# A change to a kernel

A Trainium2 kernel in Tile for eight cores. Each change is traced through the code before it is run; then its result is given, and at the end why.

## The inputs

From the reference program:

~~~python
kernel_name = 'mk_seq_postln_d1_jaxref_r4_711e97'
~~~

The reference program's inputs, by name, type and shape, before any split over the cores:

~~~text
L0_attn_x: bfloat16 [2, 2048, 256]
L0_attn_Wq: bfloat16 [256, 512]
L0_attn_Wk: bfloat16 [256, 512]
L0_attn_Wv: bfloat16 [256, 256]
L0_attn_Wo: bfloat16 [256, 256]
L0_attn_lambda_q1: bfloat16 [16]
L0_attn_lambda_k1: bfloat16 [16]
L0_attn_lambda_q2: bfloat16 [16]
L0_attn_lambda_k2: bfloat16 [16]
L0_attn_gamma: bfloat16 [256]
L0_attn_beta: bfloat16 [256]
L0_ffn_rn_g: bfloat16 [256]
L0_ffn_rn_b: bfloat16 [256]
L0_ffn_router_w: bfloat16 [8, 256]
L0_ffn_router_b: bfloat16 [8]
L0_ffn_ln_g: bfloat16 [8, 256]
L0_ffn_ln_b: bfloat16 [8, 256]
L0_ffn_w1: bfloat16 [8, 256, 1024]
L0_ffn_b1: bfloat16 [8, 1024]
L0_ffn_w2: bfloat16 [8, 1024, 256]
L0_ffn_b2: bfloat16 [8, 256]
~~~

## The kernel

This version passes the check below.

~~~python
import math
import numpy as np
import concourse.bass as bass
import concourse.tile as tile
from concourse import mybir
F32 = mybir.dt.float32
BF = mybir.dt.bfloat16
I32 = mybir.dt.int32
U32 = mybir.dt.uint32
ALU = mybir.AluOpType
ACT = mybir.ActivationFunctionType
AX = mybir.AxisListType
PSUM = bass.MemoryType.PSUM
N_CORES = 8
B, S, D, H, E, I = 2, 2048, 256, 16, 8, 1024
HD = 16
QN = 512
NB = 4
KT = 16
CH = 3
EPS = 1e-5
LAMBDA_INIT = 0.8 - 0.6 * math.exp(-0.3 * 11)
def input_shard_spec():
    return {"L0_attn_x": ("core_a", None, None)}
def kernel(tc: tile.TileContext, ins: dict, outs: list) -> None:
    nc = tc.nc
    x = ins["L0_attn_x"]
    out = outs[0]
    g = {k.replace("L0_attn_", "").replace("L0_ffn_", ""): v for k, v in ins.items()}
    mask_np = np.zeros((128, 2), np.float32)
    for p in range(128):
        mask_np[p, (p // 16) % 2] = 1.0
    mask_d = nc.inline_tensor(mask_np, name="mask_c")
    sel_np = np.zeros((E, E, 128), np.float32)
    for e in range(E):
        sel_np[e, e, :] = 1.0 / 256.0
    sel_d = nc.inline_tensor(sel_np, name="sel_c")
    ind_np = np.zeros((128, 8), np.float32)
    for p in range(128):
        ind_np[p, p // 16] = 1.0
    ind_d = nc.inline_tensor(ind_np, name="ind_c")
    iota_d = nc.inline_tensor(np.tile(np.arange(8, dtype=np.float32), (128, 1)), name="iota_c")
    from contextlib import ExitStack
    with ExitStack() as st:
        cp = st.enter_context(tc.tile_pool(name="const", bufs=1))
        wp = st.enter_context(tc.tile_pool(name="work", bufs=2))
        pp = st.enter_context(tc.tile_pool(name="probs", bufs=4))
        psb = st.enter_context(tc.tile_pool(name="psb", bufs=1, space=PSUM))
        psa = st.enter_context(tc.tile_pool(name="psa", bufs=1, space=PSUM))
        psm = st.enter_context(tc.tile_pool(name="psm", bufs=1, space=PSUM))
        early = ExitStack()
        ep = early.enter_context(tc.tile_pool(name="early", bufs=1))
        ew = early.enter_context(tc.tile_pool(name="earlyw", bufs=4))
        bigc = [0]
        BANK = 2048
        def big(nm):
            o = bigc[0] % 2 * CH
            bigc[0] += 1
            return psb.tile([128, CH * 512], F32, name=nm, tag=f"big{o}", offset=o * BANK)
        def small(nm, nb):
            o = bigc[0] % 2 * CH
            if nb == 1:
                o += 2
            return psb.tile([128, nb * 512], F32, name=nm, tag=f"sm{o}", offset=o * BANK)
        def misc(shape, dt=F32, nm="misc"):
            return psm.tile(shape, dt, name=nm, tag="misc")
        def load_w(nm, cols, eng, pool):
            t = pool.tile([128, 2, cols], BF, name="w_" + nm)
            eng.dma_start(out=t[:], in_=g[nm][:, :].rearrange("(k p) c -> p k c", p=128))
            return t
        wk = load_w("Wk", 512, nc.scalar, ep)
        mask = cp.tile([128, 2], F32, name="mask")
        nc.scalar.dma_start(out=mask[:], in_=mask_d[:, :])
        wz = cp.tile([128, 512], BF, name="wz")
        nc.vector.memset(wz[:], 0.5)
        pid = nc.sync.partition_id()
        xg = []
        for j in range(4):
            t = ep.tile([128, 4, D], BF, name=f"xg{j}")
            off = ((pid + j) % 4) * 512
            nc.sync.dma_start(out=t[:], in_=x[0, bass.ds(off, 512), :].rearrange("(t p) d -> p t d", p=128))
            xg.append(t)
            if j == 0:
                wq = load_w("Wq", 512, nc.sync, ep)
                wv = load_w("Wv", 256, nc.sync, ep)
        identf = cp.tile([128, 128], F32, name="identf")
        nc.gpsimd.memset(identf[:], 0.0)
        nc.gpsimd.affine_select(out=identf[:], in_=identf[:], pattern=[[-1, 128]], compare_op=ALU.not_equal, fill=1.0, base=0, channel_multiplier=1)
        ident = cp.tile([128, 128], BF, name="ident")
        nc.vector.tensor_copy(out=ident[:], in_=identf[:])
        V = [cp.tile([128, 4, H, HD + 1], BF, name=f"v{j}") for j in range(4)]
        for j in range(4):
            nc.gpsimd.memset(V[j][:, :, :, HD:HD + 1], 1.0)
        ones = cp.tile([128, 128], BF, name="ones")
        nc.gpsimd.memset(ones[:], 1.0)
        nhalf = cp.tile([128, 2], F32, name="nhalf")
        nc.gpsimd.memset(nhalf[:], -0.5)
        econ = cp.tile([128, 1], F32, name="econ")
        nc.gpsimd.memset(econ[:], math.e)
        lam_in = cp.tile([128, 4, HD], BF, name="lam_in")
        for i, nm in enumerate(["lambda_q1", "lambda_k1", "lambda_q2", "lambda_k2"]):
            nc.sync.dma_start(out=lam_in[:, i, :], in_=g[nm][None, :].broadcast_to([128, HD]))
        ind = cp.tile([128, 8], BF, name="ind")
        nc.gpsimd.dma_start(out=ind[:], in_=ind_d[:, :])
        bet = cp.tile([128, D], BF, name="bet")
        nc.sync.dma_start(out=bet[:], in_=g["beta"][None, :].broadcast_to([128, D]))
        prm = cp.tile([32, D], BF, name="prm")
        nc.gpsimd.memset(prm[:], 0.0)
        nc.sync.dma_start(out=prm[0:8, :], in_=g["ln_g"][:, :])
        nc.sync.dma_start(out=prm[8:16, :], in_=g["ln_b"][:, :])
        nc.sync.dma_start(out=prm[16:24, :], in_=g["router_w"][:, :])
        nc.sync.dma_start(out=prm[24:25, :], in_=g["rn_g"][None, :])
        nc.sync.dma_start(out=prm[25:26, :], in_=g["rn_b"][None, :])
        gam = cp.tile([128, D], BF, name="gam")
        nc.sync.dma_start(out=gam[:], in_=g["gamma"][None, :].broadcast_to([128, D]))
        rb = cp.tile([128, E], BF, name="rb")
        nc.sync.dma_start(out=rb[:], in_=g["router_b"][None, :].broadcast_to([128, E]))
        wo = load_w("Wo", 256, nc.sync, cp)
        iota = cp.tile([128, 8], F32, name="iota")
        nc.sync.dma_start(out=iota[:], in_=iota_d[:, :])
        b1 = cp.tile([E, I], BF, name="b1")
        nc.sync.dma_start(out=b1[:], in_=g["b1"][:, :])
        sel = cp.tile([E, E, 128], BF, name="sel")
        nc.gpsimd.dma_start(out=sel[:], in_=sel_d[:, :, :])
        b2 = cp.tile([E, D], BF, name="b2")
        nc.sync.dma_start(out=b2[:], in_=g["b2"][:, :])
        w1 = []
        w2 = []
        for e in range(E):
            t = cp.tile([128, 2, I], BF, name=f"w1_{e}")
            nc.sync.dma_start(out=t[:], in_=g["w1"][e].rearrange("(k p) c -> p k c", p=128))
            w1.append(t)
        for e in range(E):
            t = cp.tile([128, 8, D], BF, name=f"w2_{e}")
            nc.sync.dma_start(out=t[:], in_=g["w2"][e].rearrange("(i p) d -> p i d", p=128))
            w2.append(t)
        xT = [ep.tile([128, 2, 512], BF, name=f"xT{j}") for j in range(4)]
        xb = cp.tile([128, NB, D], F32, name="xb")
        KTt = [[cp.tile([128, 512], BF, name=f"kt{m}_{j}") for j in range(4)] for m in range(4)]
        QZ = [cp.tile([128, 2, QN], BF, name=f"qz{m}") for m in range(4)]
        def transpose_x(j, split=False):
            ps = misc([128, 2, 512], BF, "xt_ps")
            for t in range(4):
                for k in range(2):
                    nc.tensor.transpose(ps[:, k, t * 128:(t + 1) * 128], xg[j][:, t, k * 128:(k + 1) * 128], ident[:])
            nc.vector.tensor_copy(out=xT[j][:], in_=ps[:])
        def q_mm(ps, m, c0, c1):
            for k in range(2):
                nc.tensor.matmul(ps, lhsT=wq[:, k, m * 128:(m + 1) * 128], rhs=xT[0][:, k, c0:c1], start=(k == 0), stop=(k == 1))
        def q_proj(m, c0, c1, ps):
            q_mm(ps, m, c0, c1)
            for s in range(2):
                nc.vector.tensor_scalar(out=QZ[m][:, s, c0:c1], in0=ps, scalar1=mask[:, s:s + 1], scalar2=None, op0=ALU.mult)
        def k_proj(ps, m, j, eng=None):
            for k in range(2):
                nc.tensor.matmul(ps, lhsT=wk[:, k, m * 128:(m + 1) * 128], rhs=xT[j][:, k, :], start=(k == 0), stop=(k == 1))
            if eng is None:
                nc.vector.tensor_copy(out=KTt[m][j][:], in_=ps)
            else:
                nc.scalar.copy(out=KTt[m][j][:], in_=ps)
        def v_proj(ps, j, h, act=False):
            for t in range(2):
                for k in range(2):
                    nc.tensor.matmul(ps[:, t * 256:(t + 1) * 256], lhsT=xT[j][:, k, (2 * h + t) * 128:(2 * h + t + 1) * 128], rhs=wv[:, k, :],
                                     start=(k == 0 and t == 0), stop=(k == 1), skip_group_check=True)
            dst = V[j][:, 2 * h:2 * h + 2, :, 0:HD]
            src = ps.rearrange("p (t h d) -> p t h d", t=2, h=H)
            if act:
                nc.scalar.copy(out=dst, in_=src)
            else:
                nc.vector.tensor_copy(out=dst, in_=src)
        ET = mybir.EngineType
        st.enter_context(tc.manual_schedule(engines={ET.PE, ET.Activation, ET.DVE}))
        def warm(ps, n):
            for _ in range(n):
                nc.tensor.matmul(ps, lhsT=wz[:, 0:128], rhs=wz[:], start=True, stop=True, skip_group_check=True)
        wps = psa.tile([128, 512], F32, name="acc")
        warm(wps[:], 9)
        transpose_x(0)
        k_proj(big("k0_ps")[:, 0:512], 0, 0, eng="act")
        q_proj(0, 0, 128, wps[:, 0:128])
        def startup_piece(ci, ps):
            if ci == 0:
                v_proj(ps, 0, 0)
                transpose_x(1)
            elif ci == 1:
                v_proj(ps, 0, 1)
            elif ci == 2:
                k_proj(ps, 0, 1)
                transpose_x(2)
            elif ci == 3:
                v_proj(ps, 1, 0)
            elif ci == 4:
                v_proj(ps, 1, 1)
            elif ci == 5:
                k_proj(ps, 0, 2)
                transpose_x(3)
            elif ci == 6:
                v_proj(ps, 2, 0)
            elif ci == 7:
                v_proj(ps, 2, 1)
            elif ci == 8:
                k_proj(ps, 0, 3)
            elif ci == 9:
                v_proj(ps, 3, 0)
            elif ci == 10:
                v_proj(ps, 3, 1)
            elif ci == 11:
                q_proj(0, 128, 512, ps[:, 0:384])
            elif ci == 12:
                q_proj(1, 0, 512, ps)
        nlam = cp.tile([128, 1], F32, name="nlam")
        def lam_fn():
            prod = wp.tile([128, 2, HD], F32, name="lprod")
            lsum = wp.tile([128, 2], F32, name="lsum")
            lv = lam_in[:].rearrange("p (a b) d -> p a b d", a=2)
            nc.vector.tensor_tensor(out=prod[:], in0=lv[:, :, 0, :], in1=lv[:, :, 1, :], op=ALU.mult)
            nc.vector.tensor_reduce(out=lsum[:], in_=prod[:], axis=AX.X, op=ALU.add)
            nc.scalar.activation(out=lsum[:], in_=lsum[:], func=ACT.Exp)
            nc.vector.tensor_tensor(out=nlam[:], in0=lsum[:, 1:2], in1=lsum[:, 0:1], op=ALU.subtract)
            nc.vector.tensor_scalar(out=nlam[:], in0=nlam[:], scalar1=-LAMBDA_INIT, scalar2=None, op0=ALU.add)
        prmT = cp.tile([128, 2, 32], F32, name="prmT")
        dgb = cp.tile([128, 2, E], F32, name="dgb")
        rwT = cp.tile([128, 2, E], F32, name="rwT")
        rbias = cp.tile([128, E], F32, name="rbias")
        hold = {}
        def prep_params():
            ps = misc([128, 2, 32], BF, "prm_ps")
            for k in range(2):
                nc.tensor.transpose(ps[:, k, :], prm[:, k * 128:(k + 1) * 128], ident[0:32, 0:32])
            nc.vector.tensor_copy(out=prmT[:], in_=ps[:])
            nc.vector.tensor_tensor(out=dgb[:], in0=prmT[:, :, 8:16], in1=prmT[:, :, 0:8], op=ALU.subtract)
            nc.vector.tensor_scalar(out=dgb[:], in0=dgb[:], scalar1=1.0 / 256.0, scalar2=None, op0=ALU.mult)
            for k in range(2):
                nc.vector.tensor_scalar(out=rwT[:, k, :], in0=prmT[:, k, 16:24], scalar1=prmT[:, k, 24:25], scalar2=None, op0=ALU.mult)
            for k in range(2):
                bb = wp.tile([128, 128], F32, name="rnb_b")
                nc.vector.tensor_scalar(out=bb[:], in0=ones[:], scalar1=prmT[:, k, 25:26], scalar2=None, op0=ALU.mult)
                hold["rnb", k] = bb
        def prep_params2():
            ps = misc([128, E], F32, "rb_ps")
            for k in range(2):
                nc.tensor.matmul(ps[:], lhsT=hold["rnb", k][:], rhs=prmT[:, k, 16:24], start=(k == 0), stop=(k == 1))
            nc.vector.tensor_tensor(out=rbias[:], in0=ps[:], in1=rb[:], op=ALU.add)
            for b in range(NB):
                nc.gpsimd.tensor_tensor(out=xb[:, b, :], in0=xg[0][:, b, :], in1=bet[:], op=ALU.add)
        def prep_w1a(e):
            for k in range(2):
                bb = wp.tile([128, 128], BF, name=f"dgb_b{k}")
                nc.vector.tensor_scalar(out=bb[:], in0=ones[:], scalar1=dgb[:, k, e:e + 1], scalar2=None, op0=ALU.mult)
                hold["dgb", e, k] = bb
        def prep_w1(e, h):
            ps = misc([128, 512], F32, "beta_ps")
            for k in range(2):
                bb = hold["dgb", e, k]
                nc.tensor.matmul(ps[:], lhsT=bb[:], rhs=w1[e][:, k, h * 512:(h + 1) * 512], start=(k == 0), stop=False)
            nc.tensor.matmul(ps[:], lhsT=sel[:, e, :], rhs=b1[:, h * 512:(h + 1) * 512], start=False, stop=True)
            for k in range(2):
                sl = w1[e][:, k, h * 512:(h + 1) * 512]
                nc.vector.scalar_tensor_tensor(out=sl, in0=sl, scalar=prmT[:, k, e:e + 1], in1=ps[:], op0=ALU.mult, op1=ALU.add)
        def rsqrt(v, n):
            y = wp.tile([128, n], F32, name=f"rs_o{n}")
            nc.gpsimd.tensor_tensor(out=y[:], in0=v, in1=nhalf[:, 0:n], op=ALU.pow)
            return y[:]
        def stats(src):
            s6 = wp.tile([128, 6], F32, name="bn6")
            mv = wp.tile([128, 2], F32, name="bn2")
            nc.vector.bn_stats(out=s6[:], in_=src)
            nc.vector.bn_aggr(out=mv[:], in_=s6[:])
            return mv
        asb = [cp.tile([128, D], BF, name=f"asb{b}") for b in range(NB)]
        def finalize(b, m, acc):
            asv = wp.tile([128, 136], F32, name="asv")
            nc.vector.tensor_copy(out=asv[:], in_=acc[:, 0:136])
            av = asv[:].rearrange("p (u c) -> p u c", u=8)
            rec = wp.tile([128, 4, 2], F32, name="rec")
            nc.vector.reciprocal(out=rec[:].rearrange("p a b -> p (a b)"), in_=av[:, :, HD])
            nc.vector.tensor_scalar(out=rec[:, :, 1], in0=rec[:, :, 1], scalar1=nlam[:, 0:1], scalar2=None, op0=ALU.mult)
            tmp = wp.tile([128, 4, 2, HD], F32, name="atmp")
            nc.vector.tensor_tensor(out=tmp[:].rearrange("p a b d -> p (a b) d"), in0=av[:, :, 0:HD],
                                    in1=rec[:].rearrange("p a b -> p (a b)").unsqueeze(2).broadcast_to([128, 8, HD]), op=ALU.mult)
            nc.vector.tensor_tensor(out=asb[b][:, m * 64:(m + 1) * 64].rearrange("p (a d) -> p a d", a=4),
                                    in0=tmp[:, :, 0, :], in1=tmp[:, :, 1, :], op=ALU.add)
        GROUPS = [(0, 1), (2,), (3,)]
        GOF = {0: (0, 0), 1: (0, 1), 2: (1, 0), 3: (2, 0)}
        xnT = [cp.tile([128, 2, 128 * len(gr)], BF, name=f"xnT{i}") for i, gr in enumerate(GROUPS)]
        comb = [cp.tile([128, E], F32, name=f"comb{b}") for b in range(NB)]
        yac = [cp.tile([128, D], F32, name=f"yac{b}") for b in range(NB)]
        yout = [cp.tile([128, D], BF, name=f"yout{b}") for b in range(NB)]
        aslow = [cp.tile([128, D], BF, name=f"aslow{b}") for b in range(NB)]
        for b in range(NB):
            nc.gpsimd.memset(aslow[b][:], 0.0)
        red = cp.tile([8, 4, 8], F32, name="red")
        flag = cp.tile([128, 1], I32, name="flag")
        LIM = (4.0 * 60.0) ** 2
        def g_sq(m, j):
            srcs = [KTt[m][j][:]] if j < 4 else [QZ[m][:, s, :] for s in range(2)]
            for i, src in enumerate(srcs):
                sq = ew.tile([128, 512], BF, name="ksq")
                nc.gpsimd.tensor_tensor(out=sq[:], in0=src, in1=src, op=ALU.mult)
                hold["sq", m, j, i] = sq
        def g_sq2(m, j):
            ps = misc([8, 512], F32, "sq_ps")
            n = 1 if j < 4 else 2
            for i in range(n):
                nc.tensor.matmul(ps[:], lhsT=ind[:], rhs=hold["sq", m, j, i][:], start=(i == 0), stop=(i == n - 1))
            nc.vector.tensor_reduce(out=red[:, m, j:j + 1], in_=ps[:], axis=AX.X, op=ALU.max)
        def g_flag():
            bd = wp.tile([8, 4], F32, name="g_bd")
            nc.vector.tensor_reduce(out=bd[:], in_=red[:, :, 0:4], axis=AX.X, op=ALU.max)
            nc.vector.tensor_tensor(out=bd[:], in0=bd[:], in1=red[:, :, 4], op=ALU.mult)
            nc.vector.tensor_scalar(out=bd[:], in0=bd[:], scalar1=LIM, scalar2=None, op0=ALU.is_le)
            ok = wp.tile([8, 1], F32, name="g_ok")
            nc.vector.tensor_reduce(out=ok[:], in_=bd[:], axis=AX.X, op=ALU.min)
            nc.vector.tensor_scalar(out=ok[:], in0=ok[:], scalar1=-1.0, scalar2=1.0, op0=ALU.mult, op1=ALU.add)
            un = wp.tile([8, 128], BF, name="g_un")
            nc.vector.tensor_scalar(out=un[:], in0=ones[0:8, :], scalar1=ok[:, 0:1], scalar2=None, op0=ALU.mult)
            ps = misc([128, 1], F32, "fl_ps")
            nc.tensor.matmul(ps[:], lhsT=un[:], rhs=ones[0:8, 0:1], start=True, stop=True)
            nc.vector.tensor_copy(out=flag[:], in_=ps[:])
        def slow_head(ps, pt, b, m, hh, s, t0):
            rows = slice(32 * hh, 32 * hh + 32)
            h = m * 4 + hh
            qs = QZ[m][rows, s, b * 128:(b + 1) * 128]
            mx = wp.tile([128, 4], F32, name="sl_mx")
            for j in range(4):
                nc.tensor.matmul(ps[:, 0:512], lhsT=qs, rhs=KTt[m][j][rows, :], start=True, stop=True)
                nc.vector.tensor_reduce(out=mx[:, j:j + 1], in_=ps[:, 0:512], axis=AX.X, op=ALU.max)
            nm = wp.tile([128, 1], F32, name="sl_nm")
            nc.vector.tensor_reduce(out=nm[:], in_=mx[:], axis=AX.X, op=ALU.max)
            nc.vector.tensor_scalar(out=nm[:], in0=nm[:], scalar1=-0.25, scalar2=None, op0=ALU.mult)
            o = ps[:, 1024:1024 + HD + 1]
            for j in range(4):
                nc.tensor.matmul(ps[:, 0:512], lhsT=qs, rhs=KTt[m][j][rows, :], start=True, stop=True)
                p = wp.tile([128, 512], BF, name="sl_p")
                nc.scalar.activation(out=p[:], in_=ps[:, 0:512], func=ACT.Exp, scale=0.25, bias=nm[:, 0:1])
                for t in range(4):
                    nc.tensor.transpose(pt[:, t * 128:(t + 1) * 128], p[:, t * 128:(t + 1) * 128], ident[:])
                pT = wp.tile([128, 512], BF, name="sl_pT")
                nc.vector.tensor_copy(out=pT[:], in_=pt[:])
                for t in range(4):
                    nc.tensor.matmul(o, lhsT=pT[:, t * 128:(t + 1) * 128], rhs=V[j][:, t, h, :], start=(j == 0 and t == 0), stop=(j == 3 and t == 3))
            r = wp.tile([128, 1], F32, name="sl_r")
            nc.vector.reciprocal(out=r[:], in_=ps[:, 1024 + HD:1024 + HD + 1])
            if s == 0:
                nc.vector.tensor_scalar(out=t0[:], in0=ps[:, 1024:1024 + HD], scalar1=r[:, 0:1], scalar2=None, op0=ALU.mult)
            else:
                nc.vector.tensor_scalar(out=r[:], in0=r[:], scalar1=nlam[:, 0:1], scalar2=None, op0=ALU.mult)
                nc.vector.scalar_tensor_tensor(out=aslow[b][:, h * HD:(h + 1) * HD], in0=ps[:, 1024:1024 + HD], scalar=r[:, 0:1], in1=t0[:],
                                               op0=ALU.mult, op1=ALU.add)
        def g_if():
            fv = nc.values_load(flag[0:1, 0:1], engines=[ET.PE, ET.Activation, ET.DVE])
            ps = big("sl_ps")
            pt = misc([128, 512], BF, "sl_pt")
            with tc.If(fv > 0):
                for b in range(NB):
                    for m in range(4):
                        for hh in range(4):
                            t0 = wp.tile([128, HD], F32, name="sl_t0")
                            for s in range(2):
                                slow_head(ps, pt, b, m, hh, s, t0)
        T = {}
        def p0(b):
            nc.vector.copy_predicated(out=asb[b][:], mask=flag[:].broadcast_to([128, D]), data=aslow[b][:])
            ps = misc([128, 2, 128], BF, "at_ps")
            for k in range(2):
                nc.tensor.transpose(ps[:, k, :], asb[b][:, k * 128:(k + 1) * 128], ident[:])
            aT = wp.tile([128, 2, 128], BF, name="aT")
            nc.vector.tensor_copy(out=aT[:], in_=ps[:])
            T[b] = [aT]
        def p1(b):
            aT, = T[b]
            ps = misc([128, D], F32, "wo_ps")
            for k in range(2):
                nc.tensor.matmul(ps[:], lhsT=aT[:, k, :], rhs=wo[:, k, :], start=(k == 0), stop=(k == 1))
            mv = stats(ps[:])
            ve = wp.tile([128, 1], F32, name="ve")
            nc.vector.tensor_scalar(out=ve[:], in0=mv[:, 1:2], scalar1=EPS, scalar2=None, op0=ALU.add)
            r = rsqrt(ve[:], 1)
            t = wp.tile([128, D], F32, name="ln_t")
            nc.vector.scalar_tensor_tensor(out=t[:], in0=ps[:], scalar=mv[:, 0:1], in1=gam[:], op0=ALU.subtract, op1=ALU.mult)
            y = wp.tile([128, D], F32, name="ln_y")
            nc.vector.scalar_tensor_tensor(out=y[:], in0=t[:], scalar=r, in1=xb[:, b, :], op0=ALU.mult, op1=ALU.add)
            mv = stats(y[:])
            vv = wp.tile([128, 2], F32, name="vv")
            nc.vector.tensor_scalar(out=vv[:, 0:1], in0=mv[:, 1:2], scalar1=1.0 + EPS, scalar2=EPS * EPS, op0=ALU.mult, op1=ALU.add)
            nc.vector.tensor_scalar(out=vv[:, 1:2], in0=mv[:, 1:2], scalar1=EPS, scalar2=None, op0=ALU.add)
            r = rsqrt(vv[:], 2)
            xn = wp.tile([128, D], F32, name="xn")
            nc.vector.tensor_scalar(out=xn[:], in0=y[:], scalar1=mv[:, 0:1], scalar2=r[:, 0:1], op0=ALU.subtract, op1=ALU.mult)
            hid = wp.tile([128, D], F32, name="hid")
            nc.gpsimd.tensor_scalar(out=hid[:], in0=y[:], scalar1=mv[:, 0:1], scalar2=r[:, 1:2], op0=ALU.subtract, op1=ALU.mult)
            T[b] = [xn, hid]
        def p2(b):
            xn, hid = T[b]
            gi, go = GOF[b]
            ps = misc([128, 2, 128], F32, "xn_ps")
            for k in range(2):
                nc.tensor.transpose(ps[:, k, :], xn[:, k * 128:(k + 1) * 128], identf[:])
            nc.vector.tensor_scalar(out=xnT[gi][:, :, go * 128:(go + 1) * 128], in0=ps[:], scalar1=1.0, scalar2=None, op0=ALU.add)
            xnf = wp.tile([128, 2, 128], F32, name="xnf")
            nc.vector.tensor_copy(out=xnf[:], in_=ps[:])
            T[b] = [xnf, hid]
        def p3(b):
            xnf, hid = T[b]
            ps = misc([128, E], F32, "lg_ps")
            for k in range(2):
                nc.tensor.matmul(ps[:], lhsT=xnf[:, k, :], rhs=rwT[:, k, :], start=(k == 0), stop=(k == 1))
            lg = wp.tile([128, E], F32, name="lg")
            nc.vector.tensor_tensor(out=lg[:], in0=ps[:], in1=rbias[:], op=ALU.add)
            mx = wp.tile([128, 8], F32, name="mx")
            nc.vector.max(out=mx[:], in_=lg[:])
            ww = wp.tile([128, 2], F32, name="ww")
            nc.vector.tensor_tensor(out=ww[:, 1:2], in0=mx[:, 1:2], in1=mx[:, 0:1], op=ALU.subtract)
            nc.gpsimd.tensor_tensor(out=ww[:, 1:2], in0=econ[:], in1=ww[:, 1:2], op=ALU.pow)
            ix = wp.tile([128, 8], U32, name="ix")
            nc.vector.max_index(out=ix[:], in_max=mx[:], in_values=lg[:])
            ixf = wp.tile([128, 8], F32, name="ixf")
            nc.vector.tensor_copy(out=ixf[:], in_=ix[:])
            T[b] = [hid, ww, ixf]
        def p4(b):
            hid, ww, ixf = T[b]
            nc.vector.tensor_scalar(out=ww[:, 0:1], in0=ww[:, 1:2], scalar1=1.0, scalar2=None, op0=ALU.add)
            nc.vector.reciprocal(out=ww[:, 0:1], in_=ww[:, 0:1])
            nc.vector.tensor_tensor(out=ww[:, 1:2], in0=ww[:, 1:2], in1=ww[:, 0:1], op=ALU.mult)
            c2 = wp.tile([128, 8], F32, name="c2")
            nc.vector.tensor_scalar(out=comb[b][:], in0=iota[:], scalar1=ixf[:, 0:1], scalar2=ww[:, 0:1], op0=ALU.is_equal, op1=ALU.mult)
            nc.vector.tensor_scalar(out=c2[:], in0=iota[:], scalar1=ixf[:, 1:2], scalar2=ww[:, 1:2], op0=ALU.is_equal, op1=ALU.mult)
            nc.vector.tensor_tensor(out=comb[b][:], in0=comb[b][:], in1=c2[:], op=ALU.add)
            cb = wp.tile([128, E], BF, name="cb")
            nc.vector.tensor_copy(out=cb[:], in_=comb[b][:])
            T[b] = [hid, cb]
        def p5(b):
            hid, cb = T[b]
            ps = misc([E, 128], BF, "ct_ps")
            nc.tensor.transpose(ps[:], cb[:], ident[:])
            cT = wp.tile([E, 128], BF, name="cT")
            nc.vector.tensor_copy(out=cT[:], in_=ps[:])
            T[b] = [hid, cT]
        def p6(b):
            hid, cT = T[b]
            ps = misc([128, D], F32, "b2_ps")
            nc.tensor.matmul(ps[:], lhsT=cT[:], rhs=b2[:], start=True, stop=True)
            nc.vector.tensor_tensor(out=yac[b][:], in0=ps[:], in1=hid[:], op=ALU.add)
        POST = [(p0, 0), (p1, 1), (p2, 5), (p3, 6), (p4, 8), (p5, 9), (p6, 10)]
        hg = {}
        def g1(gi, c0):
            w = 128 * len(GROUPS[gi])
            per = CH * 512 // w
            pb = 512 // w
            c1 = min(64, c0 + per)
            if gi == 0 and c0 == 0:
                early.close()
                hg["pool"] = st.enter_context(tc.tile_pool(name="hgp", bufs=1))
                hg[0] = hg["pool"].tile([128, 64, 256], BF, name="hG", tag="hG")
            if gi == 1 and c0 == 0:
                hg[1] = hg[2] = hg["pool"].tile([128, 64, 256], BF, name="hG2", tag="hG")
            G = hg[gi][:, :, 0:256] if gi == 0 else hg[gi][:].rearrange("p c (u t) -> p (c u) t", u=2)[:, (gi - 1) * 64:gi * 64, :]
            ps = big("g1_ps")
            for c in range(c0, c1):
                e, i = divmod(c, 8)
                for k in range(2):
                    nc.tensor.matmul(ps[:, (c - c0) * w:(c - c0 + 1) * w], lhsT=w1[e][:, k, i * 128:(i + 1) * 128],
                                     rhs=xnT[gi][:, k, :], start=(k == 0 and (c - c0) % pb == 0), stop=(k == 1), skip_group_check=True)
            nc.scalar.activation(out=G[:, c0:c1, :].rearrange("p c t -> p (c t)"), in_=ps[:, 0:(c1 - c0) * w], func=ACT.Gelu)
            return c1
        def g1_all(gi):
            c = 0
            while c < 64:
                c = g1(gi, c)
        g2ps = {}
        def g2(b, e, half, alt=False):
            gi, go = GOF[b]
            G = hg[gi]
            if half == 0:
                g2ps[b, e] = psa.tile([128, 512], F32, name="acc")[:, 0:D] if alt else misc([128, D], F32, "g2_ps")[:]
            ps = g2ps[b, e]
            for i in range(4 * half, 4 * half + 4):
                c = e * 8 + i
                lh = G[:, c, go * 128:(go + 1) * 128] if gi == 0 else G[:].rearrange("p c (u t) -> p (c u) t", u=2)[:, (gi - 1) * 64 + c, :]
                nc.tensor.matmul(ps, lhsT=lh, rhs=w2[e][:, i, :], start=(i == 0), stop=(i == 7))
            if half == 1:
                nc.vector.scalar_tensor_tensor(out=yac[b][:], in0=ps, scalar=comb[b][:, e:e + 1], in1=yac[b][:], op0=ALU.mult, op1=ALU.add)
        from concourse.kernels.custom_comms.mesh import tile_mesh_allgather_device
        of = out[:, :, :].rearrange("n s d -> (n s) d").rearrange("(r b p) d -> p r b d", p=128, b=NB)
        def final(b):
            mv = stats(yac[b][:])
            ve = wp.tile([128, 1], F32, name="ve2")
            nc.vector.tensor_scalar(out=ve[:], in0=mv[:, 1:2], scalar1=EPS, scalar2=None, op0=ALU.add)
            r = rsqrt(ve[:], 1)
            nc.vector.tensor_scalar(out=yout[b][:], in0=yac[b][:], scalar1=mv[:, 0:1], scalar2=r, op0=ALU.subtract, op1=ALU.mult)
            ev = wp.tile([128, N_CORES, D], BF, name="every")
            tile_mesh_allgather_device(tc, ev[:], yout[b][:], "R p f -> S p R f", replica_groups=[list(range(N_CORES))])
            nc.sync.dma_start(out=of[:, :, b, :], in_=ev[:])
        banks = [(b, m, kp, hh) for b in range(NB) for m in range(4) for kp in range(KT // 2) for hh in range(4)]
        NST = 32
        chunks = [banks[i:i + 2] for i in range(0, NST, 2)] + [banks[i:i + CH] for i in range(NST, len(banks), CH)]
        accs = {}
        def qk(ci):
            st2 = ci * 2 < NST
            ps = small("s_ps", 2) if st2 else big("s_ps")
            pc = None
            if st2:
                pc = small("pc_ps", 1)
                bigc[0] += 1
            else:
                warm(ps[:, 0:512], 1)
            for r in range(2):
                for j, (b, m, kp, hh) in enumerate(chunks[ci]):
                    kt = 2 * kp + r
                    rows = slice(32 * hh, 32 * hh + 32)
                    nc.tensor.matmul(ps[:, j * 512 + r * 256:j * 512 + r * 256 + 256],
                                     lhsT=KTt[m][kt // 4][rows, (kt % 4) * 128:(kt % 4 + 1) * 128],
                                     rhs=QZ[m][rows, :, b * 128:(b + 1) * 128], start=True, stop=True, skip_group_check=True)
            if st2:
                startup_piece(ci, pc[:])
            return ps
        def exp(ci, ps):
            n = len(chunks[ci]) * 512
            p = pp.tile([128, CH * 512], BF, name="p_sb")
            nc.scalar.activation(out=p[:, 0:n], in_=ps[:, 0:n], func=ACT.Exp, scale=0.25)
            return p
        def av(ci, p):
            for j, (b, m, kp, hh) in enumerate(chunks[ci]):
                if (b, m) not in accs:
                    accs[(b, m)] = psa.tile([128, 512], F32, name="acc")
                acc = accs[(b, m)]
                h = m * 4 + hh
                for r in range(2):
                    kt = 2 * kp + r
                    for s in range(2):
                        u = 2 * hh + s
                        o = j * 512 + r * 256 + s * 128
                        nc.tensor.matmul(acc[:, u * 17:(u + 1) * 17], lhsT=p[:, o:o + 128],
                                         rhs=V[kt // 4][:, kt % 4, h, :], start=(kt == 0 and u == 0), stop=(kt == KT - 1), skip_group_check=True)
                if kp == KT // 2 - 1 and hh == 3:
                    finalize(b, m, acc)
        work = {}
        def at(ci, fn, *a):
            work.setdefault(ci, []).append((fn, a))
        def k_late(m, j):
            k_proj(misc([128, 512], F32, "k_ps")[:], m, j)
        def q_late(m):
            q_proj(m, 0, 512, misc([128, 512], F32, "q_ps")[:])
        n0 = NST // 2
        at(12, lam_fn)
        for j in range(4):
            at(9 + j, k_late, 1, j)
        for m in range(2, 4):
            base = n0 + int((m - 2) * 32 / CH)
            at(base + 1, q_late, m)
            for j in range(4):
                at(base + 2 + 2 * j, k_late, m, j)
        for i in range(20):
            at(14 + (i * 7) // 5, g_sq, i // 5, i % 5)
            at(16 + (i * 7) // 5, g_sq2, i // 5, i % 5)
        at(44, g_flag)
        at(46, g_if)
        at(26, prep_params)
        at(28, prep_params2)
        for e in range(E):
            at(47 + e * 5, prep_w1a, e)
            for h in range(2):
                at(49 + e * 5 + h * 2, prep_w1, e, h)
        def fin_ci(b):
            return n0 + -(-((b + 1) * 128 - NST) // CH) + 1
        for b in range(NB - 1):
            for fn, d in POST:
                at(fin_ci(b) + d, fn, b)
        pre = {fin_ci(1) + 7: [(g1_all, (0,))]}
        for e in range(E):
            for h in range(4):
                at(fin_ci(1) + 11 + e * 4 + h, g2, h // 2, e, h % 2)
        at(fin_ci(1) + 12 + 32, final, 0)
        at(fin_ci(1) + 14 + 32, final, 1)
        n = len(chunks)
        pend = []
        s_ps = qk(0)
        for ci in range(n):
            p = exp(ci, s_ps)
            pend.append((ci, p))
            if ci in pre:
                av(*pend.pop(0))
                for fn, a in pre[ci]:
                    fn(*a)
            if ci + 1 < n:
                s_ps = qk(ci + 1)
            if len(pend) > 1:
                av(*pend.pop(0))
            for fn, a in work.pop(ci, []):
                fn(*a)
        L = NB - 1
        c = g1(1, 0)
        for pr in pend:
            av(*pr)
        for ci in sorted(work):
            for fn, a in work[ci]:
                fn(*a)
        c = g1(1, c)
        p0(L)
        c = g1(1, c)
        p1(L)
        while c < 64:
            c = g1(1, c)
        g2(2, 0, 0, alt=True)
        g2(2, 0, 1)
        g2(2, 1, 0)
        g2(2, 1, 1)
        p2(L)
        c = g1(2, 0)
        p3(L)
        p4(L)
        c = g1(2, c)
        g2(2, 2, 0, alt=True)
        g2(2, 2, 1)
        p5(L)
        g2(2, 3, 0, alt=True)
        g2(2, 3, 1)
        p6(L)
        jobs = [(2, e) for e in range(4, E)] + [(L, e) for e in range(E)]
        i = 0
        while jobs or c < 64:
            if c < 64:
                c = g1(2, c)
            for _ in range(2):
                if jobs and (jobs[0][0] == 2 or jobs[0][1] * 8 + 8 <= c - 12 or c == 64):
                    b, e = jobs.pop(0)
                    g2(b, e, 0, alt=i % 2 == 1)
                    g2(b, e, 1)
                    i += 1
                    if (b, e) == (2, E - 1):
                        final(2)
        final(L)
~~~

## The check

Each version is built for the chip and then run in the instruction-level simulator with its race detector on. The run must end, and the outputs must be finite and agree with the reference within bounds. A version can fail by a data race, a semaphore race, a deadlock, NaN or inf, wrong values, a read of memory that it has not written, or a refusal by the build. The simulator fills memory that was never written with NaN and refuses most reads of bytes that still belong to an earlier tile. Tile gives a tile its slot at its first write; tiles of one tag take their slots in the order in which the code first writes them, while other ready work may be reordered; a deadlock over slots is found when the kernel is built. The race detector takes semaphore waits and drains, with what follows from them, as order. Queue order serves between TensorE's matmuls and transposes, except in the row-tile case below; on another engine it does not order a compute instruction's write after an earlier compute instruction's read, whatever the distance. It also counts as data races, when nothing orders them, two engines on one PSUM bank and 32-partition quadrant, reads included; two matmuls from different row tiles of one tiling mode into one bank and quadrant; and two Pool instructions in which different Q7 cores both read or both write the same 16 partitions, the cores being counted from each operand's start partition. A wait on an engine's compute instruction covers its earlier compute instructions. Most reads of SBUF or PSUM bytes last written under another tensor's name are refused, padding included.

## Change 1, to the kernel above

~~~diff
--- before.py
+++ after.py
@@ -35,6 +35,10 @@
     for e in range(E):
         sel_np[e, e, :] = 1.0 / 256.0
     sel_d = nc.inline_tensor(sel_np, name="sel_c")
+    seld_np = np.zeros((128, 128), np.float32)
+    for p in range(16, 128, 32):
+        seld_np[p, p - 16:p + 16] = 1.0
+    seld_d = nc.inline_tensor(seld_np, name="seld_c")
     ind_np = np.zeros((128, 8), np.float32)
     for p in range(128):
         ind_np[p, p // 16] = 1.0
@@ -51,6 +55,7 @@
         early = ExitStack()
         ep = early.enter_context(tc.tile_pool(name="early", bufs=1))
         ew = early.enter_context(tc.tile_pool(name="earlyw", bufs=4))
+        sp = early.enter_context(tc.tile_pool(name="slowp", bufs=2))
         bigc = [0]
         BANK = 2048
         def big(nm):
@@ -88,8 +93,9 @@
         nc.gpsimd.affine_select(out=identf[:], in_=identf[:], pattern=[[-1, 128]], compare_op=ALU.not_equal, fill=1.0, base=0, channel_multiplier=1)
         ident = cp.tile([128, 128], BF, name="ident")
         nc.vector.tensor_copy(out=ident[:], in_=identf[:])
-        V = [cp.tile([128, 4, H, HD + 1], BF, name=f"v{j}") for j in range(4)]
+        V = [cp.tile([128, 4, H, 32], BF, name=f"v{j}") for j in range(4)]
         for j in range(4):
+            nc.gpsimd.memset(V[j][:], 0.0)
             nc.gpsimd.memset(V[j][:, :, :, HD:HD + 1], 1.0)
         ones = cp.tile([128, 128], BF, name="ones")
         nc.gpsimd.memset(ones[:], 1.0)
@@ -115,7 +121,12 @@
         nc.sync.dma_start(out=gam[:], in_=g["gamma"][None, :].broadcast_to([128, D]))
         rb = cp.tile([128, E], BF, name="rb")
         nc.sync.dma_start(out=rb[:], in_=g["router_b"][None, :].broadcast_to([128, E]))
-        wo = load_w("Wo", 256, nc.sync, cp)
+        wo = cp.tile([128, 4, D], BF, name="wo")
+        nc.gpsimd.memset(wo[:], 0.0)
+        for hh in range(4):
+            nc.sync.dma_start(out=wo[32 * hh:32 * hh + 16, :, :], in_=g["Wo"][:, :].rearrange("(m h p) c -> h p m c", h=4, p=16)[hh])
+        seld = cp.tile([128, 128], F32, name="seld")
+        nc.sync.dma_start(out=seld[:], in_=seld_d[:, :])
         iota = cp.tile([128, 8], F32, name="iota")
         nc.sync.dma_start(out=iota[:], in_=iota_d[:, :])
         b1 = cp.tile([E, I], BF, name="b1")
@@ -268,28 +279,32 @@
             nc.vector.bn_stats(out=s6[:], in_=src)
             nc.vector.bn_aggr(out=mv[:], in_=s6[:])
             return mv
-        asb = [cp.tile([128, D], BF, name=f"asb{b}") for b in range(NB)]
-        def finalize(b, m, acc):
-            asv = wp.tile([128, 136], F32, name="asv")
-            nc.vector.tensor_copy(out=asv[:], in_=acc[:, 0:136])
-            av = asv[:].rearrange("p (u c) -> p u c", u=8)
-            rec = wp.tile([128, 4, 2], F32, name="rec")
-            nc.vector.reciprocal(out=rec[:].rearrange("p a b -> p (a b)"), in_=av[:, :, HD])
-            nc.vector.tensor_scalar(out=rec[:, :, 1], in0=rec[:, :, 1], scalar1=nlam[:, 0:1], scalar2=None, op0=ALU.mult)
-            tmp = wp.tile([128, 4, 2, HD], F32, name="atmp")
-            nc.vector.tensor_tensor(out=tmp[:].rearrange("p a b d -> p (a b) d"), in0=av[:, :, 0:HD],
-                                    in1=rec[:].rearrange("p a b -> p (a b)").unsqueeze(2).broadcast_to([128, 8, HD]), op=ALU.mult)
-            nc.vector.tensor_tensor(out=asb[b][:, m * 64:(m + 1) * 64].rearrange("p (a d) -> p a d", a=4),
-                                    in0=tmp[:, :, 0, :], in1=tmp[:, :, 1, :], op=ALU.add)
+        aT = [cp.tile([128, 4, 128], BF, name=f"aT{b}") for b in range(NB)]
+        def fin_a(b, m, acc):
+            asv = wp.tile([128, 256], F32, name="asv")
+            nc.vector.tensor_copy(out=asv[:], in_=acc[:, 0:256])
+            hold["asv", b, m] = asv
+        def fin_b(b, m):
+            asv = hold.pop(("asv", b, m))
+            ps = misc([128, 256], F32, "den_ps")
+            nc.tensor.matmul(ps[:], lhsT=seld[:], rhs=asv[:], start=True, stop=True)
+            rec = wp.tile([128, 256], F32, name="rec")
+            nc.vector.reciprocal(out=rec[:], in_=ps[:])
+            nc.vector.tensor_tensor(out=rec[:], in0=asv[:], in1=rec[:], op=ALU.mult)
+            nc.vector.scalar_tensor_tensor(out=aT[b][:, m, :], in0=rec[:, 128:256], scalar=nlam[:, 0:1], in1=rec[:, 0:128], op0=ALU.mult, op1=ALU.add)
+            if b > 0:
+                nc.vector.copy_predicated(out=aT[b][:, m, :], mask=flag[:].broadcast_to([128, 128]), data=aslT[b][:, m, :])
         GROUPS = [(0, 1), (2,), (3,)]
         GOF = {0: (0, 0), 1: (0, 1), 2: (1, 0), 3: (2, 0)}
         xnT = [cp.tile([128, 2, 128 * len(gr)], BF, name=f"xnT{i}") for i, gr in enumerate(GROUPS)]
         comb = [cp.tile([128, E], F32, name=f"comb{b}") for b in range(NB)]
         yac = [cp.tile([128, D], F32, name=f"yac{b}") for b in range(NB)]
         yout = [cp.tile([128, D], BF, name=f"yout{b}") for b in range(NB)]
-        aslow = [cp.tile([128, D], BF, name=f"aslow{b}") for b in range(NB)]
+        aslT = [cp.tile([128, 4, 128], BF, name=f"aslT{b}") for b in range(NB)]
         for b in range(NB):
-            nc.gpsimd.memset(aslow[b][:], 0.0)
+            nc.gpsimd.memset(aslT[b][:], 0.0)
+        aslow = ep.tile([128, 16, 32], BF, name="aslow")
+        nc.gpsimd.memset(aslow[:], 0.0)
         red = cp.tile([8, 4, 8], F32, name="red")
         flag = cp.tile([128, 1], I32, name="flag")
         LIM = (4.0 * 60.0) ** 2
@@ -322,31 +337,31 @@
             rows = slice(32 * hh, 32 * hh + 32)
             h = m * 4 + hh
             qs = QZ[m][rows, s, b * 128:(b + 1) * 128]
-            mx = wp.tile([128, 4], F32, name="sl_mx")
+            mx = sp.tile([128, 4], F32, name="sl_mx")
             for j in range(4):
                 nc.tensor.matmul(ps[:, 0:512], lhsT=qs, rhs=KTt[m][j][rows, :], start=True, stop=True)
                 nc.vector.tensor_reduce(out=mx[:, j:j + 1], in_=ps[:, 0:512], axis=AX.X, op=ALU.max)
-            nm = wp.tile([128, 1], F32, name="sl_nm")
+            nm = sp.tile([128, 1], F32, name="sl_nm")
             nc.vector.tensor_reduce(out=nm[:], in_=mx[:], axis=AX.X, op=ALU.max)
             nc.vector.tensor_scalar(out=nm[:], in0=nm[:], scalar1=-0.25, scalar2=None, op0=ALU.mult)
-            o = ps[:, 1024:1024 + HD + 1]
+            o = ps[:, 1024:1024 + 32]
             for j in range(4):
                 nc.tensor.matmul(ps[:, 0:512], lhsT=qs, rhs=KTt[m][j][rows, :], start=True, stop=True)
-                p = wp.tile([128, 512], BF, name="sl_p")
+                p = sp.tile([128, 512], BF, name="sl_p")
                 nc.scalar.activation(out=p[:], in_=ps[:, 0:512], func=ACT.Exp, scale=0.25, bias=nm[:, 0:1])
                 for t in range(4):
                     nc.tensor.transpose(pt[:, t * 128:(t + 1) * 128], p[:, t * 128:(t + 1) * 128], ident[:])
-                pT = wp.tile([128, 512], BF, name="sl_pT")
+                pT = sp.tile([128, 512], BF, name="sl_pT")
                 nc.vector.tensor_copy(out=pT[:], in_=pt[:])
                 for t in range(4):
                     nc.tensor.matmul(o, lhsT=pT[:, t * 128:(t + 1) * 128], rhs=V[j][:, t, h, :], start=(j == 0 and t == 0), stop=(j == 3 and t == 3))
-            r = wp.tile([128, 1], F32, name="sl_r")
+            r = sp.tile([128, 1], F32, name="sl_r")
             nc.vector.reciprocal(out=r[:], in_=ps[:, 1024 + HD:1024 + HD + 1])
             if s == 0:
                 nc.vector.tensor_scalar(out=t0[:], in0=ps[:, 1024:1024 + HD], scalar1=r[:, 0:1], scalar2=None, op0=ALU.mult)
             else:
                 nc.vector.tensor_scalar(out=r[:], in0=r[:], scalar1=nlam[:, 0:1], scalar2=None, op0=ALU.mult)
-                nc.vector.scalar_tensor_tensor(out=aslow[b][:, h * HD:(h + 1) * HD], in0=ps[:, 1024:1024 + HD], scalar=r[:, 0:1], in1=t0[:],
+                nc.vector.scalar_tensor_tensor(out=aslow[:, h, 0:HD], in0=ps[:, 1024:1024 + HD], scalar=r[:, 0:1], in1=t0[:],
                                                op0=ALU.mult, op1=ALU.add)
         def g_if():
             fv = nc.values_load(flag[0:1, 0:1], engines=[ET.PE, ET.Activation, ET.DVE])
@@ -356,23 +371,19 @@
                 for b in range(NB):
                     for m in range(4):
                         for hh in range(4):
-                            t0 = wp.tile([128, HD], F32, name="sl_t0")
+                            t0 = sp.tile([128, HD], F32, name="sl_t0")
                             for s in range(2):
                                 slow_head(ps, pt, b, m, hh, s, t0)
+                        nc.tensor.transpose(pt[:, 0:128], aslow[:, 4 * m:4 * m + 4, :].rearrange("p a d -> p (a d)"), ident[:])
+                        nc.vector.tensor_copy(out=aslT[b][:, m, :], in_=pt[:, 0:128])
         T = {}
         def p0(b):
-            nc.vector.copy_predicated(out=asb[b][:], mask=flag[:].broadcast_to([128, D]), data=aslow[b][:])
-            ps = misc([128, 2, 128], BF, "at_ps")
-            for k in range(2):
-                nc.tensor.transpose(ps[:, k, :], asb[b][:, k * 128:(k + 1) * 128], ident[:])
-            aT = wp.tile([128, 2, 128], BF, name="aT")
-            nc.vector.tensor_copy(out=aT[:], in_=ps[:])
-            T[b] = [aT]
+            if b == 0:
+                nc.vector.copy_predicated(out=aT[b][:].rearrange("p m t -> p (m t)"), mask=flag[:].broadcast_to([128, 512]), data=aslT[b][:].rearrange("p m t -> p (m t)"))
         def p1(b):
-            aT, = T[b]
             ps = misc([128, D], F32, "wo_ps")
-            for k in range(2):
-                nc.tensor.matmul(ps[:], lhsT=aT[:, k, :], rhs=wo[:, k, :], start=(k == 0), stop=(k == 1))
+            for m in range(4):
+                nc.tensor.matmul(ps[:], lhsT=aT[b][:, m, :], rhs=wo[:, m, :], start=(m == 0), stop=(m == 3))
             mv = stats(ps[:])
             ve = wp.tile([128, 1], F32, name="ve")
             nc.vector.tensor_scalar(out=ve[:], in0=mv[:, 1:2], scalar1=EPS, scalar2=None, op0=ALU.add)
@@ -442,7 +453,7 @@
             ps = misc([128, D], F32, "b2_ps")
             nc.tensor.matmul(ps[:], lhsT=cT[:], rhs=b2[:], start=True, stop=True)
             nc.vector.tensor_tensor(out=yac[b][:], in0=ps[:], in1=hid[:], op=ALU.add)
-        POST = [(p0, 0), (p1, 1), (p2, 5), (p3, 6), (p4, 8), (p5, 9), (p6, 10)]
+        POST = [(p0, 0), (p1, 0), (p2, 4), (p3, 5), (p4, 6), (p5, 7), (p6, 7)]
         hg = {}
         def g1(gi, c0):
             w = 128 * len(GROUPS[gi])
@@ -489,7 +500,7 @@
             nc.vector.tensor_scalar(out=ve[:], in0=mv[:, 1:2], scalar1=EPS, scalar2=None, op0=ALU.add)
             r = rsqrt(ve[:], 1)
             nc.vector.tensor_scalar(out=yout[b][:], in0=yac[b][:], scalar1=mv[:, 0:1], scalar2=r, op0=ALU.subtract, op1=ALU.mult)
-            ev = wp.tile([128, N_CORES, D], BF, name="every")
+            ev = cp.tile([128, N_CORES, D], BF, name="every", tag="every")
             tile_mesh_allgather_device(tc, ev[:], yout[b][:], "R p f -> S p R f", replica_groups=[list(range(N_CORES))])
             nc.sync.dma_start(out=of[:, :, b, :], in_=ev[:])
         banks = [(b, m, kp, hh) for b in range(NB) for m in range(4) for kp in range(KT // 2) for hh in range(4)]
@@ -503,8 +514,6 @@
             if st2:
                 pc = small("pc_ps", 1)
                 bigc[0] += 1
-            else:
-                warm(ps[:, 0:512], 1)
             for r in range(2):
                 for j, (b, m, kp, hh) in enumerate(chunks[ci]):
                     kt = 2 * kp + r
@@ -521,20 +530,26 @@
             nc.scalar.activation(out=p[:, 0:n], in_=ps[:, 0:n], func=ACT.Exp, scale=0.25)
             return p
         def av(ci, p):
+            segs = []
             for j, (b, m, kp, hh) in enumerate(chunks[ci]):
-                if (b, m) not in accs:
-                    accs[(b, m)] = psa.tile([128, 512], F32, name="acc")
-                acc = accs[(b, m)]
-                h = m * 4 + hh
-                for r in range(2):
+                if not segs or segs[-1][0][1:3] != (b, m):
+                    segs.append([])
+                segs[-1].append((j, b, m, kp, hh))
+            for seg in segs:
+                av_seg(ci, p, seg)
+        def av_seg(ci, p, seg):
+            for r in range(2):
+                for j, b, m, kp, hh in seg:
+                    if (b, m) not in accs:
+                        accs[(b, m)] = psa.tile([128, 512], F32, name="acc")
                     kt = 2 * kp + r
-                    for s in range(2):
-                        u = 2 * hh + s
-                        o = j * 512 + r * 256 + s * 128
-                        nc.tensor.matmul(acc[:, u * 17:(u + 1) * 17], lhsT=p[:, o:o + 128],
-                                         rhs=V[kt // 4][:, kt % 4, h, :], start=(kt == 0 and u == 0), stop=(kt == KT - 1), skip_group_check=True)
+                    o = j * 512 + r * 256
+                    nc.tensor.matmul(accs[(b, m)][32 * hh:32 * hh + 32, 0:256], lhsT=V[kt // 4][:, kt % 4, m * 4 + hh, :],
+                                     rhs=p[:, o:o + 256], start=(kt == 0), stop=(kt == KT - 1), skip_group_check=True)
+            for j, b, m, kp, hh in seg:
                 if kp == KT // 2 - 1 and hh == 3:
-                    finalize(b, m, acc)
+                    fin_a(b, m, accs[(b, m)])
+                    at(ci + 2, fin_b, b, m)
         work = {}
         def at(ci, fn, *a):
             work.setdefault(ci, []).append((fn, a))
@@ -563,16 +578,16 @@
             for h in range(2):
                 at(49 + e * 5 + h * 2, prep_w1, e, h)
         def fin_ci(b):
-            return n0 + -(-((b + 1) * 128 - NST) // CH) + 1
+            return n0 + -(-((b + 1) * 128 - NST) // CH) + 3
         for b in range(NB - 1):
             for fn, d in POST:
                 at(fin_ci(b) + d, fn, b)
-        pre = {fin_ci(1) + 7: [(g1_all, (0,))]}
+        pre = {fin_ci(1) + 5: [(g1_all, (0,))]}
         for e in range(E):
             for h in range(4):
-                at(fin_ci(1) + 11 + e * 4 + h, g2, h // 2, e, h % 2)
-        at(fin_ci(1) + 12 + 32, final, 0)
-        at(fin_ci(1) + 14 + 32, final, 1)
+                at(fin_ci(1) + 8 + e * 4 + h, g2, h // 2, e, h % 2)
+        at(fin_ci(1) + 8 + 32, final, 0)
+        at(fin_ci(1) + 10 + 32, final, 1)
         n = len(chunks)
         pend = []
         s_ps = qk(0)
@@ -587,16 +602,17 @@
                 s_ps = qk(ci + 1)
             if len(pend) > 1:
                 av(*pend.pop(0))
-            for fn, a in work.pop(ci, []):
-                fn(*a)
+            if ci in work:
+                for fn, a in work.pop(ci):
+                    fn(*a)
         L = NB - 1
         c = g1(1, 0)
         for pr in pend:
             av(*pr)
-        for ci in sorted(work):
-            for fn, a in work[ci]:
+        c = g1(1, c)
+        while work:
+            for fn, a in work.pop(min(work)):
                 fn(*a)
-        c = g1(1, c)
         p0(L)
         c = g1(1, c)
         p1(L)
~~~

### Trace

1. Hunks in order.
- `seld_np`/`seld_d`: new [128,128] constant; rows 16, 48, 80, 112 each hold ones over their own 32 columns.
- `sp`: new pool inside `early`, bufs=2, taking the `sl_*` tiles.
- `V[j]`: [128,4,16,17] becomes [128,4,16,32], zeroed, with ones in column 16.
- `wo`: [128,4,256], zeroed, heads loaded at partitions 32*hh..+16. `seld` is an F32 tile.
- `finalize` becomes `fin_a` (PSUM copy) and `fin_b` (a matmul into a `misc` tile, reciprocal, products into `aT[b]`).
- `aslow` is one ep tile; `aslT[b]` takes its transposes.
- `p0`, `p1`: transposes removed, four Wo matmuls.
- `POST` offsets, `fin_ci`, `pre`'s offset, and the `g2` and `final` times move.
- `every` moves to `cp`, one slot. `warm` leaves `qk`.
- `av`: V is stationary; outputs go to partitions 32*hh. It registers `at(ci + 2, fin_b, b, m)`.
- Tail: `work` is drained by a while loop.

2. New AV matmul: `lhsT=V[...]` is [128,32], `rhs=p[:, o:o + 256]`, output `acc[32*hh:32*hh+32, 0:256]`. With kt=0, `start` occurs once per hh. Does each start erase a neighbour's sum? The Trainium skill's PSUM page says that `first_mm` clears bank × written quadrants only, and each hh has its own quadrant. Within chunk (kp=0, hh=0..2), r=0 starts quadrants 0..2 and r=1 accumulates. K is 128 for all, so no row tiles differ. Sums stay intact.

3. Denominator. Row 32*hh+16 of acc is the sum of p. `seld` as lhsT gives out[c] = asv[16 + 32*(c//32)], positive on all 128 rows, so `reciprocal` is finite. Rows 17..31 become 0; row 16 becomes 1 + nlam, but `wo` row 16 of each quadrant is memset to 0. Columns 0:128 are s=0 and 128:256 are s=1, matching QZ's layout. Wo row m*64+hh*16+p goes to partition 32*hh+p, slot m: the `(m h p)` rearrange agrees. Values hold.

4. Segments: a chunk spanning two (b,m) is split by `segs[-1][0][1:3] != (b, m)`, so `fin_a` of the old pair precedes the first write of the new `acc`. The `psa` slot is released properly.

5. `flag`: `g_flag` at 44, `g_if` at 46. For b=1, m=0 the last bank is 159, chunk 16 + 127//3 = 58, fin_b at 60, later than 46. For b=0, `p0` runs at fin_ci(0)=16+32+3=51; the last bank 127 is in chunk 47, fin_b at 49. `aslT` is memset at setup, so it is written. The order closes by these times. `nlam` at 12 precedes the first fin_b (chunk 15, at 17).

6. Space. Const: w1+w2 65536, V 16384, KTt 16384, QZ 8192, xb 4096, aT+aslT+yac+every 16384, yout+xnT+wo+b1+sel 10240, others about 5.5K: about 142.7K bytes. `probs` 12288, `work` about 19K, `hgp` 32768. The total is about 206,500 against about 212,800, about 6 KB spare. `early` holds about 31K, less than `hgp`. The helper's own tiles are not printed. No overflow is shown.

7. `misc`: `psm.tile(shape, dt, name=nm, tag="misc")` with bufs=1. psb takes six banks, psa one, psm one, so there is exactly one misc slot. Which misc tiles stay open across work items? `g2(b, e, half)` takes its tile at half 0 and stores it in `g2ps`; half 1, one ci later, writes it again, and the `scalar_tensor_tensor` reads it. Can a fin_b land between those two?

8. Times: fin_ci(1) = 16 + 75 + 3 = 94. `at(fin_ci(1) + 8 + e * 4 + h, g2, h // 2, e, h % 2)` covers 102..133; even ci are half 0, odd ci half 1. Both halves precede any POST(2) item, since fin_ci(2)=16+118+3=137. POST(1) ends at 101. That leaves fin_b for b=2:
- m=0: bank 287, chunk 16 + 255//3 = 101, fin_b at 103, odd; appended after half 1 of g2(0,0). Safe.
- m=1: bank 319, chunk 16 + 287//3 = 111, fin_b at 113, odd. Safe.
- m=2: bank 351, chunk 16 + 319//3 = 16 + 106 = 122, fin_b at 124, even.
- m=3: bank 383, chunk 133, fin_b at 135, after g2's end.

9. At 124: 124 − 102 = 22 = 4*5 + 2, so the item is g2(1, 5, 0). It was registered before the loop; fin_b(2,2) is appended during iteration 123, when av(122) runs (`pend` holds 122 and 123). So work[124] = [g2(1,5,0), fin_b(2,2)]. The half-0 matmuls write the g2 tile; then `ps = misc([128, 256], F32, "den_ps")` needs the same single slot at its matmul. The g2 tile is released only after its last access, the half 1 matmuls and DVE op in iteration 125.

10. Can the schedule escape by running half 1 first? `tc.manual_schedule(engines={ET.PE, ET.Activation, ET.DVE})` keeps PE in code order: g2 half-0 matmuls, den_ps matmul, qk(125+1), av, then g2 half-1 matmuls. The den_ps matmul waits for the slot; the slot waits for DVE's read of g2; that waits for PE matmuls queued behind den_ps. A cycle. `alt` is False here, so the g2 tile is not in psa. The old finalize took no misc tile, so nothing previously fell between halves.

11. Do other misc users make an earlier cycle? transpose_x, prep_params, prep_params2, prep_w1, g_sq2, g_flag, k_late, q_late, p1..p3, p5, p6 and fin_b each finish their tile inside one call. `g_if` holds `pt` only inside its own call. `g1_all` at 99 uses big tiles and follows p2(1) at 98. In the tail, fin_b(3,3) runs before any tail g2. Only 124 clashes.

12. Weighing: numerics, quadrants, flag order and space close by the lines above. The certain fault is the single-slot cycle at ci=124 between `g2_ps` (1,5) and `den_ps` (2,2), independent of data and met at build time while slots are assigned. The forecast is a deadlock found by the build.

Verdict before the run: it deadlocks (chance of passing: 4 in 100).

### Result

The version deadlocked.

~~~text
concourse.bass_interp.DeadlockException: Deadlock detected!
Tile den_ps_11826 (needed by I-11827, InstMatmult from kernel.py::290) is waiting for a slot of tag 'misc' of pool 'psm' (bufs=1); all of that tag's slots are held by g2_ps_11821.
If the tiles on a line above must be live at the same time, raise bufs= for their tag or give some of them another tag.
Core 0, ins I-11829, InstReciprocal from kernel.py::292 deadlocked waiting for instruction I-11827, InstMatmult from kernel.py::290 to complete in instruction I-11829
Core 0, ins I-11830, InstTensorTensor from kernel.py::293 deadlocked waiting for instruction I-11829, InstReciprocal from kernel.py::292 to complete in instruction I-11830
Core 0, ins I-11831, InstTensorScalarPtr from kernel.py::294 deadlocked waiting for instruction I-11830, InstTensorTensor from kernel.py::293 to complete in instruction I-11831
Core 0, ins I-11832, InstCopyPredicated from kernel.py::296 deadlocked waiting for instruction I-11831, InstTensorScalarPtr from kernel.py::294 to complete in instruction I-11832
Core 0, ins I-11836, InstMatmult from kernel.py::521 deadlocked waiting for instruction I-11827, InstMatmult from kernel.py::290 to start in instruction I-11836
Core 0, ins I-11837, InstMatmult from kernel.py::521 deadlocked waiting for instruction I-11836, InstMatmult from kernel.py::521 to start in instruction I-11837
Core 0, ins I-11838, InstMatmult from kernel.py::521 deadlocked waiting for instruction I-11837, InstMatmult from kernel.py::521 to start in instruction I-11838
Core 0, ins I-11839, InstMatmult from kernel.py::5
~~~

## Trying a fix

Steps 7 to 10 found it: `den_ps_11826`, needed by the matmul I-11827 at line 290, waits for tag 'misc' of `psm` (bufs=1), held by `g2_ps_11821`. `fin_b(2, 2)` at 124 splits the halves of `g2(1, 5)`. It must run after half 1, at 125.

~~~diff
--- before.py
+++ after.py
@@ -550,5 +550,5 @@
                 if kp == KT // 2 - 1 and hh == 3:
                     fin_a(b, m, accs[(b, m)])
-                    at(ci + 2, fin_b, b, m)
+                    at((ci + 2) | 1, fin_b, b, m)
         work = {}
         def at(ci, fn, *a):
~~~

Half 0 items stand at even times from 102 to 132 and half 1 at odd ones, registered first, so an odd `fin_b` always finds `misc` free. Only the times 28, 60, 124 and 156 move, each by one; no `p1` comes earlier than its four `fin_b` calls, and `asv` keeps at most one tile waiting. No space is added. What remains is a fault hidden until now, chiefly SBUF space or a race in the new AV layout; a pass is more likely. Chance of passing: 77 in 100.

The patched version passed the check.

The run confirms that moving `fin_b` off half 0's iteration frees the slot; the patched version was not run on a chip. The patch cures the fault. It gives up one iteration of earliness for five calls: "Only the times 28, 60, 124 and 156 move" leaves out 92, chunk 90 plus 2. "It must run after half 1, at 125" is too strong: ahead of half 0 in 124 also serves. Running both halves of `g2(1, 5)` in one iteration would also close its tile before `den_ps` is written.

## Why change 1 failed

The deciding rule comes from the message with the code's order: with `bufs=1`, a `misc` tile that is open across two iterations shuts out any other `misc` tile that TensorE's code order puts between its first write and last read. The old `finalize` took no `misc` tile, which protected the split halves of `g2` there. In the repair, `(ci + 2) | 1` gives each `fin_b` an odd iteration, behind a half 1 wherever `g2` runs.

On a chip. The build stops while the instructions are being ordered, so no program exists and nothing reaches a chip.

The trace in hindsight. The forecast was right. Steps 7 to 10 decided it, and they hold. Recounting gives the same chunks for block 2 (101, 111, 122, 133) and the same iterations. The result confirms the slot cycle and its tile pair. The patched version passed with the rest of the change unaltered, so the doubts of steps 2 to 6 on quadrants, denominator, flag order and space raised no fault in that check. Step 6 did not count the helper's own tiles, which are not printed.

To carry over. When a change adds a tile to a tag, list every tile of that tag whose first write and last read lie in different iterations. Check whether the new one can fall between them while they hold all the slots of the tag.
